# A change to a kernel

A Trainium2 kernel in raw Bass. Each change is traced through the code before it is run; then its result is given, and at the end why.

## The inputs

The reference program's inputs, by name, type and shape:

~~~text
x: float32 [128, 32, 256]
ctx_512: float32 [128, 257, 64]
L0_xattn_Wq: float32 [2048, 256]
L0_xattn_w_kc_q: float32 [16, 128, 192]
L0_xattn_w_kc_kv: float32 [16, 128, 64]
L0_xattn_W_qr: float32 [16, 192, 64]
L0_xattn_W_kr: float32 [16, 64, 64]
L0_xattn_Wo: float32 [256, 2048]
L0_attn_Wq: float32 [256, 1024]
L0_attn_Wk: float32 [256, 1024]
L0_attn_Wv: float32 [256, 2048]
L0_attn_Wg: float32 [256, 2048]
L0_attn_Ws: float32 [256, 1024]
L0_attn_Wo: float32 [2048, 256]
L0_attn_g_norm_weight: float32 [128]
L0_ffn_down_w: float32 [256, 128]
L0_ffn_down_b: float32 [128]
L0_ffn_up_w: float32 [128, 256]
L0_ffn_up_b: float32 [256]
L0_ffn_router_w: float32 [256, 8]
L0_ffn_router_b: float32 [8]
L0_ffn_shared_w1: float32 [128, 128]
L0_ffn_shared_b1: float32 [128]
L0_ffn_shared_w2: float32 [128, 128]
L0_ffn_shared_b2: float32 [128]
L0_ffn_core_w: float32 [256, 256]
L0_ffn_core_b: float32 [256]
L0_ffn_e0_w1: float32 [128, 128]
L0_ffn_e0_b1: float32 [128]
L0_ffn_e0_w2: float32 [128, 128]
L0_ffn_e0_b2: float32 [128]
L0_ffn_e1_w1: float32 [128, 256]
L0_ffn_e1_b1: float32 [256]
L0_ffn_e1_w2: float32 [256, 128]
L0_ffn_e1_b2: float32 [128]
L0_ffn_e2_w1: float32 [128, 384]
L0_ffn_e2_b1: float32 [384]
L0_ffn_e2_w2: float32 [384, 128]
L0_ffn_e2_b2: float32 [128]
L0_ffn_e3_w1: float32 [128, 512]
L0_ffn_e3_b1: float32 [512]
L0_ffn_e3_w2: float32 [512, 128]
L0_ffn_e3_b2: float32 [128]
L0_ffn_e4_w1: float32 [128, 128]
L0_ffn_e4_b1: float32 [128]
L0_ffn_e4_w2: float32 [128, 128]
L0_ffn_e4_b2: float32 [128]
L0_ffn_e5_w1: float32 [128, 256]
L0_ffn_e5_b1: float32 [256]
L0_ffn_e5_w2: float32 [256, 128]
L0_ffn_e5_b2: float32 [128]
L0_ffn_e6_w1: float32 [128, 384]
L0_ffn_e6_b1: float32 [384]
L0_ffn_e6_w2: float32 [384, 128]
L0_ffn_e6_b2: float32 [128]
L0_ffn_e7_w1: float32 [128, 512]
L0_ffn_e7_b1: float32 [512]
L0_ffn_e7_w2: float32 [512, 128]
L0_ffn_e7_b2: float32 [128]
~~~

## The kernel

This version passes the check below. Parts that the changes do not touch are left out, as marked.

~~~python
from contextlib import ExitStack
import numpy as np
import concourse.bass as bass
from concourse import mybir
F32 = mybir.dt.float32
F32R = mybir.dt.float32r
ALU = mybir.AluOpType
ACT = mybir.ActivationFunctionType
X = mybir.AxisListType.X
P = 128
B, S, D = 128, 32, 256
ROWS = B * S
NT = ROWS // P
BT = P // S
DC = D // P
EPS = 1e-5
L, H, HK, CD, CQ, R = 257, 16, 128, 64, 192, 64
# ... lines 18 to 22 left out
AH, DK, DV, M = 16, 64, 128, 64
GH = 4
NG = AH // GH
HID = [128, 256, 384, 512, 128, 256, 384, 512]
NE = len(HID)
# ... lines 28 to 32 left out
def until(eng, sem, count):
    if not (isinstance(count, int) and count <= 0):
        eng.wait_ge(sem, count)
# ... lines 36 to 43 left out
        def at(o):
            u = t + o
            if isinstance(u, int) and not 0 <= u < units:
                return None
            return u, (b + o) % group, i + (b + o) // group
# ... lines 49 to 60 left out
def row_statistics(sem, block, ctx, nc, stats, mean, rstd, half, tag, x_sb=None, x_loaded=()):
# ... lines 62 to 66 left out
    def _(dve):
        if x_sb is not None:
# ... lines 69 to 73 left out
            dve.wait_ge(stats_done, NT)
        dve.tensor_tensor(mean[:, :], stats[:, :, 1], stats[:, :, 4], ALU.add).then_inc(step_done, 1)
        dve.tensor_tensor(diff[:, :], stats[:, :, 1], stats[:, :, 4], ALU.subtract).then_inc(step_done, 1)
        dve.tensor_tensor(var[:, :], stats[:, :, 2], stats[:, :, 5], ALU.add).then_inc(step_done, 1)
        dve.wait_ge(step_done, 3)
        dve.tensor_scalar(mean[:, :], mean[:, :], 0.5, None, ALU.mult).then_inc(step_done, 1)
        dve.scalar_tensor_tensor(diff[:, :], diff[:, :], 0.25, diff[:, :], ALU.mult, ALU.mult).then_inc(step_done, 1)
        dve.tensor_scalar(var[:, :], var[:, :], 1.0 / D, EPS, ALU.mult, ALU.add).then_inc(step_done, 1)
        dve.wait_ge(step_done, 6)
        dve.tensor_tensor(var[:, :], var[:, :], diff[:, :], ALU.add).then_inc(var_done, 1)
    @block.gpsimd
    def _(pool):
        pool.wait_ge(var_done, 1)
        pool.tensor_tensor(rstd[:, :], var[:, :], half[:, 0:NT], ALU.pow).then_inc(rstd_done, 1)
def transposed_rows(nc, sem, x_sb, mean, rstd, ident, place, tag):
    RING = 4
    with ExitStack() as ctx:
# ... lines 91 to 95 left out
        def _(dve):
            def step(at):
                i, b, _ = at(0)
                until(dve, turn_done, i - RING + 1)
                dve.tensor_scalar(xn[:, b, :], x_sb[:, i, :], mean[:, bass.ds(i, 1)], rstd[:, bass.ds(i, 1)],
                                  ALU.subtract, ALU.mult).then_inc(xn_ready, 1)
# ... lines 102 to 113 left out
        def _(act):
            def step(at):
                i, b, _ = at(0)
                until(act, turn_done, i + 1)
                act.activation(place(i), turned[:, b, 0:D].rearrange("p (c b s) -> p c b s", c=DC, b=BT),
                               ACT.Copy).then_inc(place_done, 1)
            steps(act, step, NT, RING, 0, 0)
def fold_weights(nc, sem, w, hh, qmap, gmap, omap, tag, beside=None):
    with ExitStack() as ctx:
        def sb(name, shape):
            return ctx.enter_context(nc.sbuf_tensor(f"{tag}_{name}", shape, F32))
        def banks(name):
            return [ctx.enter_context(nc.psum_tensor(f"{tag}_{name}{k}", [P, 512], F32)) for k in range(2)]
# ... lines 127 to 129 left out
        loaded = [sem(f"{tag}_{n}_loaded") for n in ("q", "g", "o")]
# ... lines 131 to 137 left out
        def _(sp):
            sp.dma_start(wq[:, :, :], w["wq"][h0 * HK:(h0 + HH) * HK, :].rearrange("(h k) d -> k h d", k=HK)).then_inc(loaded[0], 16)
            sp.dma_start(wkq[:, :, :], w["wkq"][h0:h0 + HH].rearrange("h k q -> k h q")).then_inc(loaded[0], 16)
            sp.dma_start(wqr[:, :, :], w["wqr_t"][h0:h0 + HH].rearrange("h r q -> r h q")).then_inc(loaded[1], 16)
            sp.dma_start(wkr[:, :, :], w["wkr_t"][h0:h0 + HH].rearrange("h r d -> r h d")).then_inc(loaded[1], 16)
            sp.dma_start(wkv[:, :, :], w["wkv"][h0:h0 + HH].rearrange("h k d -> k h d")).then_inc(loaded[2], 16)
            sp.dma_start(wo[:, :, :], w["xwo_t"][h0 * HK:(h0 + HH) * HK, :].rearrange("(h k) d -> k h d", k=HK)).then_inc(loaded[2], 16)
        @block.tensor
        def _(pe):
            pe.wait_ge(loaded[0], 32)
            for h in range(HH):
# ... lines 149 to 154 left out
                if h == 0:
                    pe.wait_ge(loaded[1], 32)
                    pe.wait_ge(loaded[2], 32)
# ... lines 158 to 164 left out
                pe.matmul(o_ps[n][e:e + CD, 0:D], wkv[:, h, :], wo[:, h, :], start=True, stop=True).then_inc(product_done, 1)
        @block.scalar
        def _(act):
            for h in range(HH):
                n, e = h % 2, h % 2 * CD
                act.wait_ge(product_done, 3 * h + 1)
                act.activation(qmap[0][:, :, h, :], q_ps[n][0:QC, :].rearrange("p (c d) -> p c d", c=2), ACT.Copy).then_inc(q_copied, 1)
                act.wait_ge(product_done, 3 * h + 2)
                act.activation(gmap[:, :, h, :], g_ps[n][0:QC, 0:2 * CD].rearrange("p (c d) -> p c d", c=2), ACT.Copy).then_inc(g_copied, 1)
                act.wait_ge(product_done, 3 * h + 3)
                act.activation(omap[e:e + CD, h // 2, :], o_ps[n][e:e + CD, 0:D], ACT.Copy).then_inc(o_copied, 1)
# ... lines 176 to 181 left out
def make_queries(nc, sem, qmap, gmap, cos_q, sin_q, xnt, queries, tag):
    units = S // SG * NP
    with ExitStack() as ctx:
        def sb(name, shape):
            return ctx.enter_context(nc.sbuf_tensor(f"{tag}_{name}", shape, F32))
# ... lines 187 to 201 left out
        def _(act):
            def step(at):
                if at(2):
                    u, n, g = at(2)
                    for k in range(2):
# ... lines 207 to 209 left out
                        act.activation(half(turned_high, n, k), half(turned, n, k), ACT.Copy).then_inc(high_ready, 1)
                if at(1):
# ... lines 212 to 214 left out
                    act.activation(maps[n % 2][:, :, :, 0, :], map_ps[0][:, :, :, :], ACT.Copy).then_inc(map_copied[0], 1)
# ... lines 216 to 260 left out
        def _(pe):
            def step(at):
                if at(1):
# ... lines 264 to 266 left out
                    for e in range(2):
                        until(pe, map_copied[e], u)
                        for m in range(DC):
# ... lines 270 to 273 left out
                if at(0):
# ... lines 275 to 278 left out
                    for s in range(SG):
                        s_at = g * SG + s
                        for m in range(DC):
                            last = pe.matmul(query_ps[n % 2][:, s, :], maps[n % 2][:, m, s, :, :],
                                             xnt[:, m, bass.ds(s_at, 1), :], start=m == 0, stop=m == DC - 1)
                    last.then_inc(query_done, 1)
            steps(pe, step, units, NP, 1, 0)
def attend(nc, sem, w, x_sb, queries, omap, cos_k, sin_k, ident, tag, stats=None, ahead=()):
    with ExitStack() as ctx:
        def sb(name, shape):
            return ctx.enter_context(nc.sbuf_tensor(f"{tag}_{name}", shape, F32))
        def ps(name, shape):
            return ctx.enter_context(nc.psum_tensor(f"{tag}_{name}", shape, F32))
# ... lines 292 to 295 left out
        keys_high, keys_low, query_high, query_low = (
            [ctx.enter_context(nc.sbuf_tensor(f"{tag}_{name}{n}", shape, F32R)) for n in range(2)]
# ... lines 298 to 300 left out
        total = sb("total", [P, 2, 2])
# ... lines 302 to 312 left out
        names = ("cleared", "rows_cleared", "product", "swapped", "keys_ready",
                 "query0_high_ready", "query0_low_ready", "query1_high_ready", "query1_low_ready", "keys_low_ready", "keys_turned", "keys_t_ready", "scored", "peak_ready",
                 "padded", "weighed", "weights_turned", "weights_t0", "weights_t1", "summed", "inverted", "context_ready",
                 "context_turned", "context_t_ready", "projected", "added", "stats_done", "ahead_loaded")
# ... lines 317 to 321 left out
        def _(sp):
            sp.wait_ge(s["cleared"], 1)
            def step(at):
                if at(4):
                    u, n, g = at(4)
                    until(sp, s["product"], u - 3)
                    until(sp, s["swapped"], u - 3)
                    full = (LC - 1) * LN
# ... lines 330 to 336 stand in the diff
                last = pool.memset(raw[n][:, LC - 1, :], 0.0)
            last.then_inc(s["cleared"], 1)
            for t in keys:
                pool.memset(t[:, :, :, :], 0.0)
            for t in query_high + query_low:
# ... lines 342 to 344 left out
            def step(at):
# ... lines 346 to 351 left out
                if at(3):
# ... lines 353 to 356 left out
                    pool.tensor_tensor(direct[:, :, :], raw[n][:, :, :], cos_k[:, :, :], ALU.mult).then_inc(s["product"], 1)
                    pool.tensor_tensor(swap[:, :, 0:h], raw[n][:, :, h:CD], sin_k[:, :, 0:h], ALU.mult)
                    pool.tensor_tensor(swap[:, :, h:CD], raw[n][:, :, 0:h], sin_k[:, :, h:CD], ALU.mult).then_inc(s["swapped"], 1)
# ... lines 360 to 362 left out
                    for e in range(2):
                        last = pool.tensor_tensor(keys[n][0:LN, :, e, :], direct[:, :, :], swap[:, :, :], ALU.add)
# ... lines 365 to 367 left out
        def _(pe):
            def step(at):
# ... lines 370 to 382 left out
                if at(-2):
                    u, n, g = at(-2)
                    pe.wait_ge(s["context_ready"], u + 1)
                    pe.wait_ge(s["keys_low_ready"], min(u + 4, B) if isinstance(u, int) else u + 4)
# ... lines 387 to 406 left out
                if at(-2) and at(-2)[1] == BT - 1:
                    u, n, g = at(-2)
                    pe.wait_ge(s["context_t_ready"], u + 1)
                    pe.wait_ge(s["weighed"], min(u + 3, B) if isinstance(u, int) else u + 3)
                    for c in range(DC):
# ... lines 412 to 422 left out
                            last = pe.matmul(sum_ps[:, e * CD:(e + 1) * CD], weights_t[n % 2][:, e, c, :], keys[n][:, c, 0, :],
                                             start=c == 0, stop=c == LC - 1)
                    last.then_inc(s["summed"], 1)
            pe.wait_ge(s["padded"], 1)
            pe.wait_ge(s["rows_cleared"], 1)
# ... lines 428 to 435 stand in the diff
                if at(2):
                    u, n, g = at(2)
                    act.activation(of_pairs(query_high[n % 2][0:CD, 0, :]), queries[0:CD, :, :, bass.ds(u, 1)].rearrange("p a s o -> p a (s o)"),
                                   ACT.Copy).then_inc(s["query0_high_ready"], 1)
                if at(-2):
# ... lines 441 to 444 left out
                    act.activation(context_t[:, :, n, :], turn_ps[:, 0:P].rearrange("p (a s) -> p a s", a=NP), ACT.Copy).then_inc(s["context_t_ready"], 1)
                if at(2):
# ... lines 447 to 450 left out
                    act.activation(keys_high[n % 2][:, :], turn_ps[:, 0:LC * LN], ACT.Copy).then_inc(s["keys_t_ready"], 1)
                if at(0):
# ... lines 453 to 455 left out
                    act.activation(weights_t[n % 2][0:LN, 0, :, :], weight_ps[0:LN, 0, 0:LC * P].rearrange("p (c q) -> p c q", c=LC), ACT.Copy).then_inc(s["weights_t0"], 1)
                if at(1):
                    u, n, g = at(1)
                    act.wait_ge(s["peak_ready"], u + 1)
                    until(act, s["weights_turned"], u - 1)
                    until(act, s["inverted"], u - 1)
                    for e in range(2):
                        last = act.activation(weights[n % 2][:, e, 0:L], score_ps[n % 2][:, e, 0:L], ACT.Exp, bias=peak[:, n % 2, e:e + 1],
# ... lines 464 to 470 stand in the diff
                dve.memset(weights_t[n][:, :, :, :], 0.0)
                last = dve.memset(weights[n][:, :, L:LC * LN], 0.0)
            last.then_inc(s["padded"], 1)
            dve.wait_ge(s["padded"], 1)
            dve.wait_ge(s["rows_cleared"], 1)
            def step(at):
                if at(-1):
                    u, n, g = at(-1)
                    dve.wait_ge(s["weighed"], u + 1)
                    dve.reciprocal(inverse[:, n % 2, :], total[:, n % 2, :]).then_inc(s["inverted"], 1)
                if at(2):
                    u, n, g = at(2)
                    until(dve, s["scored"], u - 1)
                    mine = queries[CD:P, :, :, bass.ds(u, 1)].rearrange("p a s o -> p a (s o)")
                    dve.tensor_scalar(of_pairs(query_high[n % 2][CD:P, 1, :]), mine, 1.0, None, ALU.mult).then_inc(s["query1_high_ready"], 1)
                    dve.wait_ge(s["query1_high_ready"], u + 1)
                    dve.tensor_tensor(of_pairs(query_low[n % 2][CD:P, 1, :]), mine, of_pairs(query_high[n % 2][CD:P, 1, :].bitcast(F32)),
                                      ALU.subtract).then_inc(s["query1_low_ready"], 1)
                if at(1):
# ... lines 490 to 492 left out
                    dve.tensor_reduce(peak[:, n % 2, :], score_ps[n % 2][:, :, 0:L], X, ALU.max, negate=True).then_inc(s["peak_ready"], 1)
# ... lines 494 to 503 left out
                if at(-2) and at(-2)[1] == BT - 1:
                    u, n, g = at(-2)
                    dve.wait_ge(s["projected"], g + 1)
                    rows = x_sb[:, g, :].rearrange("p (c d) -> p c d", c=DC)
                    dve.tensor_tensor(rows, project_ps, rows, ALU.add).then_inc(s["added"], 1)
                    if stats is not None:
                        dve.wait_ge(s["added"], g + 1)
                if at(-1):
# ... lines 512 to 515 left out
                    dve.tensor_tensor(context[n % 2][:, :, :], sum_ps[:, 0:2 * CD].rearrange("p (e d) -> p e d", e=2),
                                      inverse[:, n % 2, :].unsqueeze(2).to_broadcast([P, 2, CD]), ALU.mult).then_inc(s["context_ready"], 1)
                if stats is not None and at(-2) and at(-2)[1] == BT - 1:
# ... lines 519 to 521 left out
def split_weights(sem, block, ctx, nc, w, raw, wo_split, norm_w, others, tag):
    wo = ctx.enter_context(nc.sbuf_tensor(f"{tag}_wo", [DV, AH, D], F32))
# ... lines 524 to 528 left out
    def _(sp):
        sp.dma_start(wo[:, :, :], w["awo"].rearrange("(h v) n -> v h n", v=DV)).then_inc(wo_loaded, 16)
        sp.dma_start(scaled[:, :], norm_w.rearrange("(v o) -> v o", o=1)).then_inc(wo_loaded, 16)
        for to, source in others:
            sp.dma_start(to[:, :, :], source.rearrange("(c p) n -> p c n", p=P)).then_inc(others_loaded, 16)
        sp.wait_ge(others_loaded, 16 * len(others))
    @block.gpsimd
    def _(pool):
        pool.wait_ge(wo_loaded, 32)
        pool.tensor_scalar(wo[:, :, :], wo[:, :, :], scaled[:, 0:1], 0.5, ALU.mult, ALU.mult).then_inc(wo_scaled, 1)
    @block.scalar
    def _(act):
        for k, (full, (high, low)) in enumerate(parts):
            if k == len(raw):
                act.wait_ge(wo_scaled, 1)
            act.activation(high[:, :, :], full[:, :, :], ACT.Copy).then_inc(high_ready, 1)
# ... lines 545 to 549 left out
def slot_attention(nc, sem, w, x_sb, mean, rstd, ident, mask, weights, wide, stats, tag="s"):
    units = NT * NG
    with ExitStack() as ctx:
        def sb(name, shape):
            return ctx.enter_context(nc.sbuf_tensor(f"{tag}_{name}", shape, F32))
        def ring(name, n, shape):
            return [sb(f"{name}{k}", shape) for k in range(n)]
        def ps(name, shape):
            return ctx.enter_context(nc.psum_tensor(f"{tag}_{name}", shape, F32))
        GK, GM, GV = GH * DK, GH * M, GH * DV
        wq, wk, ws, wv, wg, wo = weights
# ... lines 561 to 565 left out
        values, gate = carve(4), carve(4)
        qk = [t.rearrange("p (a j r) -> p a j r", a=2, j=2) for t in carve(2)]
        tanh, squares, heads = carve(3)
        first, second = (t.rearrange("p (e j r) -> p e j r", e=2, j=2) for t in carve(2))
        rows = sb("rows", [P, D])
        rows_t = sb("rows_t", [P, DC, P])
        rows_high, rows_low = (ctx.enter_context(nc.sbuf_tensor(f"{tag}_rows_{n}", [P, DC, P], F32R)) for n in ("high", "low"))
# ... lines 573 to 579 left out
        prob = sb("prob", [P, GM])
        total = ring("total", 2, [P, GH])
# ... lines 582 to 586 left out
        s_ps, qk_ps, vg_ps, out_ps = ps("s_ps", [P, 512]), ps("qk_ps", [P, 512]), ps("vg_ps", [P, 512]), ps("out_ps", [P, 512])
# ... lines 588 to 590 left out
        names = ("stats_done", "slots_high_ready", "slots_low_ready", "mask_exact_ready", "rows_high_ready", "rows_low_ready", "heads_high_ready", "heads_low_ready", "mask_ready", "power_ready",
                 "rows_ready", "rows_turned", "rows_t_ready", "s_done", "clipped_ready", "slots_ready",
                 "qk_done", "qk_ready", "v_done", "v_ready", "g_done", "tanh_ready", "gate_ready",
# ... lines 594 to 599 left out
        def upto(n):
            return min(n, units) if isinstance(n, int) else n
        def by_head(ap, width):
            return ap.rearrange("p (h k) -> p h k", k=width)
        def over(ap, width):
            return ap.unsqueeze(2).to_broadcast([P, GH, width])
        @block.gpsimd
        def _(pool):
            pool.memset(minus_half[:, :], -0.5).then_inc(s["power_ready"], 1)
            pool.wait_ge(s["power_ready"], 1)
            def step(at):
                if at(-1):
# ... lines 612 to 614 left out
                    pool.tensor_tensor(prob_z[:, :], prob[:, :], inv_z[n % 2][:, :], ALU.mult).then_inc(s["prob_z_ready"], 1)
# ... lines 616 to 621 left out
                    u, n, g = at(1)
                    pool.wait_ge(s["slots_high_ready"], u + 1)
                    until(pool, s["z_done"], u)
                    pool.tensor_tensor(slots_low[:, :], slots[n % 2][:, :], slots_high[:, :].bitcast(F32), ALU.subtract).then_inc(s["slots_low_ready"], 1)
                if at(2) and at(2)[1] == 0:
# ... lines 627 to 632 stand in the diff
        def _(pe):
            pe.wait_ge(s["mask_exact_ready"], 1)
            def step(at):
# ... lines 636 to 642 stand in the diff
                        last = pe.matmul(s_ps[:, 0:GM], rows_t[:, c, :], ws[:, c, n * GM:(n + 1) * GM], start=c == 0, stop=c == DC - 1)
                    last.then_inc(s["s_done"], 1)
                    until(pe, s["qk_ready"], u)
                    until(pe, s["heads_high_ready"], u - 3)
                    until(pe, s["heads_low_ready"], u - 3)
                    for a, weight in enumerate((wq, wk)):
                        for j in range(2):
                            for c in range(DC):
                                last = pe.matmul(qk_ps[:, (2 * a + j) * P:(2 * a + j + 1) * P],
                                                 weight[:, c, n * GK + j * P:n * GK + (j + 1) * P], rows_t[:, c, :],
                                                 start=c == 0, stop=c == DC - 1)
# ... lines 654 to 663 left out
                if at(0):
# ... lines 665 to 670 left out
                    pe.matmul(s_ps[:, 256:256 + GM], mask_exact[:, :], slots_low[:, :], start=True, stop=False)
                    pe.matmul(s_ps[:, 256:256 + GM], mask_exact[:, :], slots_high[:, :], start=False, stop=True).then_inc(s["z_done"], 1)
# ... lines 673 to 685 left out
                if at(1):
                    u, n, g = at(1)
                    until(pe, s["gate_ready"], u)
                    pe.wait_ge(s["rows_low_ready"], g + 1)
                    for c in range(DC):
                        last = split_product(pe, vg_ps[:, :], (rows_high[:, c, :], rows_low[:, c, :]),
                                             [half[:, c, n * GV:(n + 1) * GV] for half in wv], c == 0, c == DC - 1)
# ... lines 693 to 726 left out
                if at(2) and at(2)[1] == 0:
# ... lines 728 to 732 left out
                    last.then_inc(s["rows_turned"], 1)
# ... lines 734 to 755 left out
        def _(act):
            def step(at):
                if at(-1):
# ... lines 759 to 762 left out
                    act.activation(prob[:, :], ok[:, :], ACT.Exp).then_inc(s["prob_ready"], 1)
                if at(1):
# ... lines 765 to 767 left out
                    act.activation(qk[n % 2][:, :, :, :], qk_ps[:, :].rearrange("p (a j r) -> p a j r", a=2, j=2), ACT.Copy).then_inc(s["qk_ready"], 1)
# ... lines 769 to 777 left out
                if at(0):
# ... lines 779 to 781 left out
                    act.activation(slots_t[n % 2][:, :, :], slot_ps[:, 0:GM].rearrange("p (j r) -> p j r", j=2), ACT.Copy).then_inc(s["slots_t_ready"], 1)
                if at(1):
# ... lines 784 to 787 left out
                    act.activation(slots_high[:, :], slots[n % 2][:, :], ACT.Copy).then_inc(s["slots_high_ready"], 1)
                if at(1):
# ... lines 790 to 792 left out
                    act.activation(values[n][:, :], vg_ps[:, :], ACT.Copy).then_inc(s["v_ready"], 1)
                if at(-1):
# ... lines 795 to 797 left out
                    act.activation(prob_t[:, :, :], slot_ps[:, 0:GM].rearrange("p (j r) -> p j r", j=2), ACT.Copy).then_inc(s["prob_t_ready"], 1)
                if at(1):
                    u, n, g = at(1)
                    act.wait_ge(s["g_done"], u + 1)
                    until(act, s["gate_ready"], u)
                    act.activation(tanh[:, :], vg_ps[:, :], ACT.Tanh, scale=0.5).then_inc(s["tanh_ready"], 1)
# ... lines 804 to 810 stand in the diff
                    act.wait_ge(s["heads_turned"], u + 1)
                    until(act, s["projected"], u)
                    until(act, s["heads_low_ready"], u)
                    act.activation(heads_high[:, :, :], qk_ps[:, :].rearrange("p (h r) -> p h r", h=GH), ACT.Copy).then_inc(s["heads_high_ready"], 1)
            steps(act, step, units, NG, 2, 2)
        @block.vector
        def _(dve):
            dve.tensor_scalar(mask_exact[:, :], mask[:, :], 1.0, None, ALU.mult).then_inc(s["mask_exact_ready"], 1)
            dve.tensor_scalar(mask_q[:, :], mask[:, :], float(DK) ** -0.5, None, ALU.mult).then_inc(s["mask_ready"], 1)
            dve.wait_ge(s["mask_ready"], 1)
            def step(at):
                if at(-4) and at(-4)[1] == NG - 1:
                    dve.wait_ge(s["added"], at(-4)[2] + 1)
                if at(-1):
# ... lines 825 to 828 left out
                    dve.tensor_tensor(ok[:, :], slot_ps[:, 256:256 + GM], inv_z[n % 2][:, :], ALU.mult).then_inc(s["ok_ready"], 1)
                    dve.wait_ge(s["ok_ready"], u + 1)
                    dve.tensor_reduce(peak[:, :], by_head(ok[:, :], M), X, ALU.max).then_inc(s["peak_ready"], 1)
# ... lines 832 to 836 left out
                if at(1):
# ... lines 838 to 840 left out
                    dve.tensor_scalar(slots[n % 2][:, :], s_ps[:, 0:GM], -32.0, 32.0, ALU.max, ALU.min).then_inc(s["clipped_ready"], 1)
                if at(-1):
                    u, n, g = at(-1)
                    dve.wait_ge(s["prob_ready"], u + 1)
                    dve.tensor_reduce(total[n % 2][:, :], by_head(prob[:, :], M), X, ALU.add).then_inc(s["total_ready"], 1)
                if at(-2):
                    u, n, g = at(-2)
                    dve.wait_ge(s["total_ready"], u + 1)
                    dve.scalar_tensor_tensor(eps_sum[:, :], total[n % 2][:, :], EPS, total[n % 2][:, :], ALU.mult, ALU.mult).then_inc(s["eps_ready"], 1)
# ... lines 850 to 852 left out
                    dve.scalar_tensor_tensor(mean_sq[:, :], square_sum[:, :], 1.0 / DV, eps_sum[:, :], ALU.mult, ALU.add).then_inc(s["mean_sq_ready"], 1)
                if at(0):
# ... lines 855 to 857 left out
                    dve.tensor_tensor(first[:, :, :, :], pair_ps[:, :, 0:2 * P].rearrange("p e (j r) -> p e j r", j=2),
                                      mask_q[:, :].unsqueeze(1).unsqueeze(1).to_broadcast([P, 2, 2, P]), ALU.mult).then_inc(s["first_ready"], 1)
                    dve.wait_ge(s["z_done"], u + 1)
                    until(dve, s["prob_z_ready"], u - 1)
                    dve.reciprocal(inv_z[n % 2][:, :], s_ps[:, 256:256 + GM]).then_inc(s["inv_z_ready"], 1)
                if at(-2):
                    u, n, g = at(-2)
                    dve.wait_ge(s["root_ready"], u + 1)
                    dve.wait_ge(s["gate_ready"], u + 1)
                    until(dve, s["heads_turned"], u)
                    for h in range(GH):
# ... lines 869 to 883 stand in the diff
                    until(dve, s["head_done"], u)
                    dve.tensor_tensor(second[:, :, :, :], pair_ps[:, :, 0:2 * P].rearrange("p e (j r) -> p e j r", j=2),
                                      mask[:, :].unsqueeze(1).unsqueeze(1).to_broadcast([P, 2, 2, P]), ALU.mult).then_inc(s["second_ready"], 1)
                if at(-3) and at(-3)[1] == NG - 1:
                    u, n, g = at(-3)
                    dve.wait_ge(s["projected"], u + 1)
                    dve.tensor_tensor(x_sb[:, g, :], out_ps[:, 0:D], x_sb[:, g, :], ALU.add).then_inc(s["added"], 1)
                if at(3) and at(3)[1] == 0:
                    u, n, g = at(3)
                    until(dve, s["rows_turned"], g)
                    dve.tensor_scalar(rows[:, :], x_sb[:, g, :], mean[:, bass.ds(g, 1)], rstd[:, bass.ds(g, 1)],
                                      ALU.subtract, ALU.mult).then_inc(s["rows_ready"], 1)
            steps(dve, step, units, NG, 3, 4)
def route(nc, sem, w, rows_t, coef, mix, w2, b1, ident, experts_loaded, w1, w1_split, tag="r"):
    groups = NT // TG
    with ExitStack() as ctx:
        def sb(name, shape):
            return ctx.enter_context(nc.sbuf_tensor(f"{tag}_{name}", shape, F32))
# ... lines 902 to 913 stand in the diff
        b2_to = sb("b2_to", [NE + 1, NE + 2])
        gelu_b1 = sb("gelu_b1", [P, NCH])
        spread = sb("spread", [P, NCH, NE + 2])
        flat_ps = [ps(f"flat_ps{n}", [P, 512]) for n in range(2)]
        logit_ps = [ps(f"logit_ps{n}", [P, 512]) for n in range(2)]
        mix_ps = ps("mix_ps", [P, 512])
        names = ("loaded", "w1_high_ready", "w1_low_ready", "flat_done", "flat_ready", "logit_done", "logit_ready",
                 "w2_scaled", "chain", "shifted", "exp_done", "gap_ready", "ratio_done", "cleared", "gelu_done",
# ... lines 922 to 934 stand in the diff
        def _(pool):
            pool.memset(spread[:, :, :], 0.0).then_inc(s["cleared"], 1)
            pool.wait_ge(s["w1_high_ready"], 1)
            pool.tensor_tensor(w1_split[1][:, :, :], w1[:, :, :], w1_split[0][:, :, :].bitcast(F32), ALU.subtract).then_inc(s["w1_low_ready"], 1)
        @block.tensor
        def _(pe):
            pe.wait_ge(s["loaded"], 16 * 6)
            def step(at):
                if at(0):
                    u, n, g = at(0)
                    until(pe, s["flat_ready"], u - 1)
                    for c in range(DC):
                        last = pe.matmul(flat_ps[n][0:NE, :], router_w[:, c, :], rows_t[:, c, bass.ds(u * TG * P, TG * P)],
                                         start=c == 0, stop=c == DC - 1)
                    last.then_inc(s["flat_done"], 1)
                if at(-1):
# ... lines 951 to 953 left out
                    for k in range(TG):
                        last = pe.transpose(logit_ps[n][:, k * NE:(k + 1) * NE], flat[n][:, k, :], ident[0:NE, 0:NE])
# ... lines 956 to 958 left out
            pe.matmul(mix_ps[0:NE + 2, 0:FL], b2_to[:, :], b2[:, :], start=True, stop=False)
            for c in range(NCH):
                last = pe.matmul(mix_ps[0:NE + 2, 0:FL], spread[:, c, :], w2[:, c + 1, :], start=False, stop=c == NCH - 1)
            last.then_inc(s["mix_done"], 1)
        @block.scalar
        def _(act):
            act.wait_ge(experts_loaded, 48)
            act.activation(gelu_b1[:, :], b1[:, 1:NCH + 1], ACT.Gelu).then_inc(s["gelu_done"], 1)
            def step(at):
# ... lines 968 to 970 left out
                act.activation(flat[n][:, :, :], flat_ps[n][0:NE, :].rearrange("e (k r) -> e k r", k=TG), ACT.Copy).then_inc(s["flat_ready"], 1)
            steps(act, step, groups, 2, 0, 0, loop=False)
            act.activation(w1_split[0][:, :, :], w1[:, :, :], ACT.Copy).then_inc(s["w1_high_ready"], 1)
            act.wait_ge(s["shifted"], 1)
            act.activation(prob[:, :, :], logits[:, :, :], ACT.Exp).then_inc(s["exp_done"], 1)
# ... lines 976 to 978 left out
            act.activation(mix[:, :], mix_ps[0:NE + 2, 0:FL], ACT.Copy).then_inc(s["mix_ready"], 1)
        @block.vector
        def _(dve):
            link = [0]
            def then(ins):
                link[0] += 1
                ins.then_inc(s["chain"], 1)
                dve.wait_ge(s["chain"], link[0])
            dve.wait_ge(s["loaded"], 16 * 6)
            dve.wait_ge(experts_loaded, 48)
            dve.tensor_scalar(w2[:, 0, :], w2[:, 0, :], 0.1, None, ALU.mult).then_inc(s["w2_scaled"], 1)
            then(dve.scalar_tensor_tensor(router_b[:, :], cost[:, :], -COST_LAMBDA, router_b[:, :], ALU.mult, ALU.add))
            dve.wait_ge(s["gelu_done"], 1)
            dve.wait_ge(s["cleared"], 1)
            for c in range(NCH):
                e = CHUNK_EXPERT[c]
                dve.tensor_scalar(spread[:, c, e:e + 1], gelu_b1[:, c:c + 1], -1.0, None, ALU.mult)
            dve.tensor_copy(spread[:, :, NE], gelu_b1[:, :]).then_inc(s["spread_ready"], 1)
            def step(at):
                u, n, g = at(0)
                dve.wait_ge(s["logit_done"], u + 1)
                dve.tensor_tensor(logits[:, bass.ds(u * TG, TG), :], logit_ps[n][:, 0:TG * NE].rearrange("p (k e) -> p k e", e=NE),
                                  router_b[:, :].unsqueeze(1).to_broadcast([P, TG, NE]), ALU.add).then_inc(s["logit_ready"], 1)
            steps(dve, step, groups, 2, 0, 0, loop=False)
            dve.wait_ge(s["logit_ready"], groups)
            def each(ap):
                return ap.unsqueeze(2).to_broadcast([P, NT, NE])
            then(dve.tensor_reduce(peak[:, :], logits[:, :, :], X, ALU.max))
            dve.tensor_tensor(logits[:, :, :], logits[:, :, :], each(peak[:, :]), ALU.subtract).then_inc(s["shifted"], 1)
            dve.wait_ge(s["exp_done"], 1)
# ... lines 1009 to 1027 stand in the diff
            then(dve.reciprocal(g_first[:, :], total[:, :]))
            then(dve.tensor_tensor(g_second[:, :], ratio[:, :], g_first[:, :], ALU.mult))
            dve.tensor_tensor(is_first[:, :, :], is_first[:, :, :], each(g_first[:, :]), ALU.mult)
            dve.tensor_tensor(is_second[:, :, :], is_second[:, :, :], each(g_second[:, :]), ALU.mult)
            dve.memset(coef[:, :, NE + 1], 0.1)
            then(dve.tensor_tensor(coef[:, :, NE], g_first[:, :], g_second[:, :], ALU.add))
            then(dve.tensor_tensor(coef[:, :, 0:NE], is_first[:, :, :], is_second[:, :, :], ALU.add))
def experts(nc, sem, out, x_sb, rows_t, coef, mix, w1, w2, b1, dense, dense_loaded, ident, tag="e"):
    CH = NCH + 1
    TR = TG * P
    units = NT // TG * CH
    NEX = NE + 1
# ... lines 1040 to 1043 left out
    with ExitStack() as ctx:
        def sb(name, shape):
            return ctx.enter_context(nc.sbuf_tensor(f"{tag}_{name}", shape, F32))
        def ps(name):
            return ctx.enter_context(nc.psum_tensor(f"{tag}_{name}", [P, 512], F32))
# ... lines 1049 to 1052 left out
        gelu_x = sb("gelu_x", [P, DC, TR])
        coef_now = sb("coef_now", [P, TG, NE + 2])
        coef_t = sb("coef_t", [NE + 2, TG, P])
# ... lines 1056 to 1066 left out
        def _(sp):
# ... lines 1068 to 1071 left out
            steps(sp, step, NT // TG, 2, 0, 0)
            sp.wait_ge(s["stored"], 16 * NT // TG)
        @block.gpsimd
        def _(pool):
            pool.wait_ge(dense_loaded, 16 * len(dense))
            pool.tensor_tensor(bias[:, :], bias[:, :], bias2[:, :], ALU.add).then_inc(s["bias_ready"], 1)
            pool.wait_ge(s["bias_ready"], 1)
            pool.tensor_tensor(x_sb[:, :, :], x_sb[:, :, :], bias[:, :].unsqueeze(1).to_broadcast([P, NT, D]), ALU.add).then_inc(s["bias_added"], 1)
        @block.tensor
        def _(pe):
            pe.wait_ge(dense_loaded, 16 * len(dense))
            def step(at):
# ... lines 1084 to 1115 left out
                if at(-2) and at(-2)[1] == CH - 1:
# ... lines 1117 to 1119 left out
                    pe.wait_ge(s["gelu_h_ready"], min(g + 2, NT // TG) if isinstance(g, int) else g + 2)
# ... lines 1121 to 1147 left out
        def _(act):
            act.wait_ge(dense_loaded, 16 * len(dense))
            def step(at):
# ... lines 1151 to 1155 left out
                if at(3) and at(3)[1] == 0:
# ... lines 1157 to 1159 left out
                    act.activation(gelu_high[:, :], gelu_h[:, :], ACT.Copy).then_inc(s["gelu_high_ready"], 1)
# ... lines 1161 to 1173 left out
        def _(dve):
            dve.wait_ge(s["bias_added"], 1)
            def step(at):
# ... lines 1177 to 1199 left out
                if at(-2) and at(-2)[1] == CH - 1:
                    u, n, g = at(-2)
                    for r in range(2):
                        dve.wait_ge(s["out_done"], 2 * g + r + 1)
                        rows = x_sb[:, bass.ds(g * TG + 2 * r, 2), :]
                        dve.tensor_tensor(rows, (out_ps, h_ps)[r][:, :].rearrange("p (k d) -> p k d", k=2), rows, ALU.add).then_inc(s["x_ready"], 1)
                if at(8) and at(8)[1] == 0:
                    u, n, g = at(8)
                    until(dve, s["coef_turned"], g)
                    dve.tensor_scalar(coef_now[:, :, :], coef[:, bass.ds(g * TG, TG), :], 1.0, None, ALU.mult).then_inc(s["coef_ready"], 1)
                if at(5) and at(5)[1] == 0:
# ... lines 1211 to 1213 left out
                    dve.tensor_copy(coef_t[:, :, :], turn_ps[0:NE + 2, :].rearrange("p (k r) -> p k r", k=TG)).then_inc(s["coef_t_ready"], 1)
            steps(dve, step, units, CH, 8, 2)
CONSTANTS = {
    "ident": [P, P], "mask": [P, P], "minus_half": [P, NT],
# ... lines 1218 to 1221 left out
def perceiver_block(nc, w, out):
    with ExitStack() as ctx:
# ... lines 1224 to 1231 left out
        x_sb = ctx.enter_context(nc.sbuf_tensor("x_sb", [P, NT, D], F32))
        mean = ctx.enter_context(nc.sbuf_tensor("mean", [P, NT], F32))
        rstd = ctx.enter_context(nc.sbuf_tensor("rstd", [P, NT], F32))
        stats = ctx.enter_context(nc.sbuf_tensor("stats", [P, NT, 6], F32))
        const = {n: ctx.enter_context(nc.sbuf_tensor(n, shape, F32)) for n, shape in CONSTANTS.items()}
        ident, minus_half = const["ident"], const["minus_half"]
        wide = ctx.enter_context(nc.sbuf_tensor("wide", [P, DC * ROWS], F32))
        assert DC * ROWS == 2 * DC * AH * DV
        wv, wg = (wide[:, k * DC * AH * DV:(k + 1) * DC * AH * DV].rearrange("p (c n) -> p c n", c=DC) for k in range(2))
        with ExitStack() as one:
            def sb(name, shape):
                return one.enter_context(nc.sbuf_tensor(name, shape, F32))
            rotation = {n: sb(n, shape) for n, shape in ROTATIONS.items()}
            x_loaded, const_loaded = [sem(f"x_loaded{j}") for j in range(4)], sem("const_loaded")
            with nc.Block() as block:
                @block.sync
                def _(sp):
                    rows = w["x"].rearrange("b s d -> (b s) d").rearrange("(i p) d -> p i d", p=P)
                    q = NT // len(x_loaded)
# ... lines 1251 to 1253 left out
                def _(act):
                    for n, to in (const | rotation).items():
                        act.dma_start(to[:], w[n]).then_inc(const_loaded, 16)
                    act.wait_ge(const_loaded, 16 * len(const | rotation))
# ... lines 1258 to 1265 stand in the diff
                    if hh == 0:
                        fold_weights(nc, sem, w, hh, qmap, gmap, omap, f"f{hh}", beside=lambda block, ctx: row_statistics(
                            sem, block, ctx, nc, stats, mean, rstd, minus_half, "n1", x_sb, x_loaded))
                        transposed_rows(nc, sem, x_sb, mean, rstd, ident,
# ... lines 1270 to 1274 left out
                attend(nc, sem, w, x_sb, queries, omap, rotation["cos_k"], rotation["sin_k"], ident, f"a{hh}",
                       stats=stats if last else None, ahead=slot_weights if last else ())
        semaphores_end()
        with ExitStack() as rest:
            def sb(name, shape):
                return rest.enter_context(nc.sbuf_tensor(name, shape, F32))
            with ExitStack() as two:
                def halves(name, shape):
                    return [two.enter_context(nc.sbuf_tensor(f"{name}_{half}", shape, F32R)) for half in ("high", "low")]
                wv_split, wg_split, wo_split = halves("wv", [P, DC, AH * DV]), halves("wg", [P, DC, AH * DV]), halves("wo", [DV, AH, D])
                wq, wk, ws = (two.enter_context(nc.sbuf_tensor(n, [P, DC, AH * DK], F32)) for n in ("wq", "wk", "ws"))
                with ExitStack() as temporary, nc.Block() as block:
                    row_statistics(sem, block, temporary, nc, stats, mean, rstd, minus_half, "n2")
                    split_weights(sem, block, temporary, nc, w, [(wv, wv_split), (wg, wg_split)], wo_split, w["norm_w"],
# ... lines 1289 to 1293 left out
            dense = bias, bias2, down_w, down_b, core_w, up_w = (
                sb("bias", [P, D]), sb("bias2", [P, D]), sb("down_w", [P, DC, FL]), sb("down_b", [P, 1]),
                sb("core_w", [P, DC, D]), sb("up_w", [P, D]))
            experts_loaded, dense_loaded = sem("experts_loaded"), sem("dense_loaded")
            with ExitStack() as temporary, nc.Block() as block:
                row_statistics(sem, block, temporary, nc, stats, mean, rstd, minus_half, "n3")
                @block.sync
                def _(sp):
# ... lines 1302 to 1308 left out
                    sp.dma_start(bias[:, :], w["core_b"].partition_broadcast(P)).then_inc(dense_loaded, 16)
                    sp.dma_start(bias2[:, :], w["up_b"].partition_broadcast(P)).then_inc(dense_loaded, 16)
            rows_t = wide[:, :].rearrange("p (c r) -> p c r", c=DC)
            coef, mix = sb("coef", [P, NT, NE + 2]), sb("mix", [NE + 2, FL])
            transposed_rows(nc, sem, x_sb, mean, rstd, ident,
                            lambda i: rows_t[:, :, bass.ds(i * P, P)].rearrange("p c (b s) -> p c b s", b=BT), "t3")
            route(nc, sem, w, rows_t, coef, mix, w2, b1, ident, experts_loaded, w1, w1_split)
            experts(nc, sem, out, x_sb, rows_t, coef, mix, w1_split, w2, b1, dense, dense_loaded, ident)
def constants():
    f32 = np.float32
    def tables(length, dim):
        inv = f32(1.0) / np.power(f32(10000.0), np.arange(0, dim, 2, dtype=f32) / f32(dim))
        f = np.arange(length, dtype=f32)[:, None] * inv[None, :].astype(f32)
        return np.repeat(np.sin(f), 2, axis=-1), np.repeat(np.cos(f), 2, axis=-1)
    row = np.arange(P)
    sin_k, cos_k = (np.concatenate([a[:L], np.zeros((LC * LN - L, CD), f32)]).reshape(LC, LN, CD).transpose(1, 0, 2)
                    for a in tables(L, CD))
    sign = np.where(np.arange(CD) < CD // 2, f32(-1), f32(1))
    sin_q, cos_q = (a.reshape(S, 2, QC).transpose(2, 1, 0) for a in tables(S, CQ))
    out = {
        "ident": np.eye(P), "minus_half": np.full((P, NT), -0.5),
# ... lines 1330 to 1336 stand in the diff
    return {n: np.ascontiguousarray(a, dtype=f32) for n, a in out.items()}
def lay_out(i):
    names = ["shared"] + [f"e{e}" for e in range(NE)]
    return {
        "x": i["x"], "ctx": i["ctx_512"],
# ... lines 1342 to 1344 left out
        "awq": i["L0_attn_Wq"], "awk": i["L0_attn_Wk"], "aws": i["L0_attn_Ws"], "awv": i["L0_attn_Wv"],
        "awg": i["L0_attn_Wg"], "awo": i["L0_attn_Wo"], "norm_w": i["L0_attn_g_norm_weight"],
        **{n: i[f"L0_ffn_{n}"] for n in ("router_w", "router_b", "down_w", "down_b", "core_w", "core_b", "up_w", "up_b")},
        "w1": np.concatenate([i[f"L0_ffn_{e}_w1"] for e in names], axis=1),
        "b1": np.concatenate([i[f"L0_ffn_{e}_b1"] for e in names]).reshape(-1, P).T,
        "w2": np.concatenate([i[f"L0_ffn_{e}_w2"] for e in names]),
        "b2": np.stack([i[f"L0_ffn_{e}_b2"] for e in names[1:] + names[:1]]),
    }
def kernel(**inputs):
# ... lines 1354 to 1356 left out
    inputs = {n: np.asarray(a) for n, a in inputs.items()}
    arrays, w = {}, {}
    for name, a in {**lay_out(inputs), **constants()}.items():
        arrays[f"in_{name}"] = np.ascontiguousarray(a)
        w[name] = nc.dram_tensor(f"in_{name}", a.shape, F32, kind="ExternalInput").ap()
    out = nc.dram_tensor("out", [B, S, D], F32, kind="ExternalOutput").ap()
# ... lines 1363 to 1365 left out
~~~

## The check

Each version is built for the chip and then run in the instruction-level simulator with its race detector on. The run must end, and the outputs must be finite and agree with the reference within bounds. A version can fail by a data race, a semaphore race, a deadlock, NaN or inf, wrong values, a read of memory that it has not written, or a refusal by the build. The simulator fills memory that was never written with NaN and refuses most reads of bytes that still belong to an earlier tile. The race detector takes semaphore waits and drains, with what follows from them, as order. Queue order serves between TensorE's matmuls and transposes, except in the row-tile case below; on another engine it does not order a compute instruction's write after an earlier compute instruction's read, whatever the distance. It also counts as data races, when nothing orders them, two engines on one PSUM bank and 32-partition quadrant, reads included; two matmuls from different row tiles of one tiling mode into one bank and quadrant; and two Pool instructions in which different Q7 cores both read or both write the same 16 partitions, the cores being counted from each operand's start partition. A wait on an engine's compute instruction covers its earlier compute instructions. Most reads of SBUF or PSUM bytes last written under another tensor's name are refused, padding included.

## Change 1, to the kernel above

~~~diff
--- before.py
+++ after.py
@@ -330,7 +330,11 @@
                     kv = w["ctx"][bass.ds(u, 1), :, :]
                     sp.dma_start(raw[n][:, 0:LC - 1, :], kv[:, 0:full, :].rearrange("o (c p) d -> p (o c) d", p=LN)).then_inc(raw_loaded[n], 16)
                     sp.dma_start(raw[n][0:L - full, LC - 1, :], kv[:, full:L, :].rearrange("o p d -> p (o d)")).then_inc(raw_loaded[n], 16)
+                if at(0) and isinstance(at(0)[0], int) and at(0)[0] < len(ahead):
+                    to, source = ahead[at(0)[0]]
+                    sp.dma_start(to, source).then_inc(s["ahead_loaded"], 16)
             steps(sp, step, B, 4, 4, 0)
+            until(sp, s["ahead_loaded"], 16 * len(ahead))
         @block.gpsimd
         def _(pool):
             for n in range(4):
@@ -428,8 +432,6 @@
             steps(pe, step, B, 4, 2, 2)
         @block.scalar
         def _(act):
-            for to, source in ahead:
-                act.dma_start(to, source).then_inc(s["ahead_loaded"], 16)
             act.wait_ge(s["padded"], 1)
             act.wait_ge(s["rows_cleared"], 1)
             def step(at):
@@ -464,7 +466,6 @@
                                               accum_out=total[:, n % 2, e:e + 1])
                     last.then_inc(s["weighed"], 1)
             steps(act, step, B, 4, 2, 2)
-            until(act, s["ahead_loaded"], 16 * len(ahead))
         @block.vector
         def _(dve):
             for n in range(2):
@@ -627,6 +628,7 @@
                     u, n, g = at(2)
                     pool.wait_ge(s["rows_t_ready"], g + 1)
                     pool.wait_ge(s["rows_high_ready"], g + 1)
+                    pool.wait_ge(s["rows_high_ready"], g + 1)
                     pool.tensor_tensor(rows_low[:, :, :], rows_t[:, :, :], rows_high[:, :, :].bitcast(F32), ALU.subtract).then_inc(s["rows_low_ready"], 1)
             steps(pool, step, units, NG, 2, 2)
         @block.tensor
@@ -636,7 +638,6 @@
                 if at(1):
                     u, n, g = at(1)
                     pe.wait_ge(s["rows_t_ready"], g + 1)
-                    pe.wait_ge(s["rows_high_ready"], g + 1)
                     until(pe, s["inv_z_ready"], u - 1)
                     until(pe, s["clipped_ready"], u)
                     for c in range(DC):
@@ -804,7 +805,6 @@
                 if at(2) and at(2)[1] == 0:
                     u, n, g = at(2)
                     act.wait_ge(s["rows_turned"], g + 1)
-                    act.activation(rows_high[:, :, :], s_ps[:, 0:D].rearrange("p (c r) -> p c r", c=DC), ACT.Copy).then_inc(s["rows_high_ready"], 1)
                     act.activation(rows_t[:, :, :], s_ps[:, 0:D].rearrange("p (c r) -> p c r", c=DC), ACT.Copy).then_inc(s["rows_t_ready"], 1)
                 if at(-2):
                     u, n, g = at(-2)
@@ -869,15 +869,19 @@
                         col = slice(h * DV, (h + 1) * DV)
                         last = dve.scalar_tensor_tensor(heads[:, col], head_ps[:, col], root[:, h:h + 1], gate[n][:, col], ALU.mult, ALU.mult)
                     last.then_inc(s["heads_ready"], 1)
-                if at(1):
-                    u, n, g = at(1)
-                    dve.wait_ge(s["tanh_ready"], u + 1)
-                    dve.scalar_tensor_tensor(gate[n][:, :], tanh[:, :], 1.0, vg_ps[:, :], ALU.add, ALU.mult).then_inc(s["gate_ready"], 1)
                 if at(-2):
                     u, n, g = at(-2)
                     dve.wait_ge(s["heads_high_ready"], u + 1)
                     dve.tensor_tensor(heads_low[:, :, :], qk_ps[:, :].rearrange("p (h r) -> p h r", h=GH),
                                       heads_high[:, :, :].bitcast(F32), ALU.subtract).then_inc(s["heads_low_ready"], 1)
+                if at(1):
+                    u, n, g = at(1)
+                    dve.wait_ge(s["tanh_ready"], u + 1)
+                    dve.scalar_tensor_tensor(gate[n][:, :], tanh[:, :], 1.0, vg_ps[:, :], ALU.add, ALU.mult).then_inc(s["gate_ready"], 1)
+                if at(2) and at(2)[1] == 0:
+                    u, n, g = at(2)
+                    dve.wait_ge(s["rows_t_ready"], g + 1)
+                    dve.tensor_copy(rows_high[:, :, :], rows_t[:, :, :]).then_inc(s["rows_high_ready"], 1)
                 if at(-1):
                     u, n, g = at(-1)
                     dve.wait_ge(s["second_done"], u + 1)
@@ -902,12 +906,11 @@
         def ps(name, shape):
             return ctx.enter_context(nc.psum_tensor(f"{tag}_{name}", shape, F32))
         router_w, router_b, cost = sb("router_w", [P, DC, NE]), sb("router_b", [P, NE]), sb("cost", [P, NE])
-        lower = sb("lower", [P, NE, NE])
+        falling = sb("falling", [P, NE])
         flat = [sb(f"flat{n}", [NE, TG, P]) for n in range(2)]
         logits, prob = sb("logits", [P, NT, NE]), sb("prob", [P, NT, NE])
         peak, total, inverse = (sb(n, [P, NT]) for n in ("peak", "total", "inverse"))
-        above, same = sb("above", [P, NT, NE, NE]), sb("same", [P, NT, NE, NE])
-        rank, is_first, is_second, picked = (sb(n, [P, NT, NE]) for n in ("rank", "is_first", "is_second", "picked"))
+        is_first, is_second = sb("is_first", [P, NT, NE]), sb("is_second", [P, NT, NE])
         p_first, p_second, gap, ratio, g_first, g_second = (
             sb(n, [P, NT]) for n in ("p_first", "p_second", "gap", "ratio", "g_first", "g_second"))
         b2 = sb("b2", [NE + 1, FL])
@@ -922,13 +925,12 @@
                  "spread_ready", "mix_done", "mix_ready")
         s = {n: sem(f"{tag}_{n}") for n in names}
         block = ctx.enter_context(nc.Block())
-        shape4 = [P, NT, NE, NE]
         @block.sync
         def _(sp):
             sp.dma_start(router_w[:, :, :], w["router_w"].rearrange("(c p) e -> p c e", p=P)).then_inc(s["loaded"], 16)
             for t, n in ((router_b, "router_b"), (cost, "cost")):
                 sp.dma_start(t[:, :], w[n].partition_broadcast(P)).then_inc(s["loaded"], 16)
-            sp.dma_start(lower[:, :, :], w["lower"].partition_broadcast(P)).then_inc(s["loaded"], 16)
+            sp.dma_start(falling[:, :], w["falling"].partition_broadcast(P)).then_inc(s["loaded"], 16)
             sp.dma_start(b2[:, :], w["b2"]).then_inc(s["loaded"], 16)
             sp.dma_start(b2_to[:, :], w["b2_to"]).then_inc(s["loaded"], 16)
         @block.gpsimd
@@ -1009,19 +1011,14 @@
             then(dve.tensor_reduce(total[:, :], prob[:, :, :], X, ALU.add))
             then(dve.reciprocal(inverse[:, :], total[:, :]))
             then(dve.tensor_tensor(prob[:, :, :], prob[:, :, :], each(inverse[:, :]), ALU.mult))
-            mine = prob[:, :, :].unsqueeze(3).to_broadcast(shape4)
-            other = prob[:, :, :].unsqueeze(2).to_broadcast(shape4)
-            dve.tensor_tensor(above[:, :, :, :], other, mine, ALU.is_gt)
-            then(dve.tensor_tensor(same[:, :, :, :], other, mine, ALU.is_equal))
-            then(dve.tensor_tensor(same[:, :, :, :], same[:, :, :, :], lower[:, :, :].unsqueeze(1).to_broadcast(shape4), ALU.mult))
-            then(dve.tensor_tensor(above[:, :, :, :], above[:, :, :, :], same[:, :, :, :], ALU.add))
-            then(dve.tensor_reduce(rank[:, :, :], above[:, :, :, :], X, ALU.add))
-            dve.tensor_scalar(is_first[:, :, :], rank[:, :, :], 0.0, None, ALU.is_equal)
-            then(dve.tensor_scalar(is_second[:, :, :], rank[:, :, :], 1.0, None, ALU.is_equal))
-            then(dve.tensor_tensor(picked[:, :, :], prob[:, :, :], is_first[:, :, :], ALU.mult))
-            then(dve.tensor_reduce(p_first[:, :], picked[:, :, :], X, ALU.add))
-            then(dve.tensor_tensor(picked[:, :, :], prob[:, :, :], is_second[:, :, :], ALU.mult))
-            then(dve.tensor_reduce(p_second[:, :], picked[:, :, :], X, ALU.add))
+            for best, p_best in ((is_first, p_first), (is_second, p_second)):
+                then(dve.tensor_reduce(p_best[:, :], prob[:, :, :], X, ALU.max))
+                then(dve.tensor_tensor(best[:, :, :], prob[:, :, :], each(p_best[:, :]), ALU.is_equal))
+                then(dve.tensor_tensor(best[:, :, :], best[:, :, :], falling[:, :].unsqueeze(1).to_broadcast([P, NT, NE]), ALU.mult))
+                then(dve.tensor_reduce(total[:, :], best[:, :, :], X, ALU.max))
+                then(dve.tensor_tensor(best[:, :, :], best[:, :, :], each(total[:, :]), ALU.is_equal))
+                if best is is_first:
+                    then(dve.scalar_tensor_tensor(prob[:, :, :], best[:, :, :], -2.0, prob[:, :, :], ALU.mult, ALU.add))
             dve.tensor_tensor(gap[:, :], p_second[:, :], p_first[:, :], ALU.subtract).then_inc(s["gap_ready"], 1)
             dve.wait_ge(s["ratio_done"], 1)
             then(dve.tensor_scalar(total[:, :], ratio[:, :], 1.0, None, ALU.add))
@@ -1258,8 +1255,7 @@
             xnt = wide[:, :].rearrange("p (c s b) -> p c s b", c=DC, s=S)
             queries = sb("queries", [P, NP, S, B])
             gmap, omap = sb("gmap", [QC, 2, HH, CD]), sb("omap", [P, NP, D])
-            slot_weights = [(to, w[n].rearrange("(c p) n -> p c n", p=P))
-                            for n, to in (("awv", wv), ("awg", wg))]
+            slot_weights = [(to[:, c, :], w[n][c * P:(c + 1) * P, :]) for n, to in (("awv", wv), ("awg", wg)) for c in range(DC)]
             for hh in range(2):
                 with ExitStack() as half:
                     qmap = [half.enter_context(nc.sbuf_tensor(f"qmap{hh}_{part}", [QC, 2, HH, D], F32R)) for part in ("high", "low")]
@@ -1330,7 +1326,7 @@
         "mask": (row[:, None] // S == row[None, :] // S) & (row[:, None] <= row[None, :]),
         "cos_k": cos_k, "sin_k": sin_k * sign, "cos_q": cos_q,
         "cost": [2 * FL * h for h in HID],
-        "lower": np.tril(np.ones((NE, NE)), -1),
+        "falling": np.arange(NE, 0, -1),
         "b2_to": [[float(k == NE + (e == NE)) for k in range(NE + 2)] for e in range(NE + 1)],
         "sin_q": np.stack([sin_q[:, 1], -sin_q[:, 0]], axis=1),
     }
~~~

### Trace

1. Hunks in order.
- `attend` sp: up to `len(ahead)` DMAs move to the sync queue, guarded by `isinstance(at(0)[0], int)`; sync now ends with `until(sp, s["ahead_loaded"], 16 * len(ahead))`.
- `attend` act: the DMAs and the closing wait leave.
- `slot_attention` pool: a second identical `rows_high_ready` wait.
- PE: its `rows_high_ready` wait goes.
- act: its write of `rows_high` from `s_ps` goes.
- dve: `gate` moves behind `heads_low`; a `tensor_copy` of `rows_t` into `rows_high` follows.
- `route`: `lower`, `above`, `same`, `rank`, `picked` go; `falling` [128, 8] and a two-pass top-2 loop arrive.
- `perceiver_block`: `slot_weights` becomes four per-`c` entries.
- constants: `falling` = 8..1.

2. Ahead DMAs, shapes. `DC` = 2, so there are 2 x 2 = 4 entries. `to[:, c, :]` is [128, 2048] and `w[n][c * P:(c + 1) * P, :]` is [128, 2048]. Together they cover the rows that the `(c p) n -> p c n` form covered. For `hh` = 0, `ahead=()` and the closing count is 0, so `until` issues nothing. For the last half the count is 64, all four increments come from sync, and the full total is awaited; no smaller count on this semaphore is awaited in the printed lines.

3. Are all four issued? The guard needs `u` = 0, 1, 2, 3 to be Python ints, so trips t = 0..3 must be peeled from the dynamic loop. The body of `steps` is largely left out. With lead 4 and lag 0 (`steps(sp, step, B, 4, 4, 0)`) a loop starting at t = 0 would skip them and the wait for 64 would hang. Indirect evidence exists in `transposed_rows`: `until(dve, turn_done, i - RING + 1)` has counts -3..0 at i = 0..3, and `until` drops a nonpositive count only for an int. Its ACT partner uses `steps(act, step, NT, RING, 0, 0)`. That form makes sense when the first group of four is unrolled even at lag 0. The DVE call itself is not printed, so this stays the main residue. Later int trips have `u` >= 4 and issue nothing.

4. Do these DMAs overwrite live data? `wv` and `wg` view `wide`, as does `xnt`. `xnt` is read by the matmuls in `make_queries`, and the old code wrote the same bytes from this same `attend` block at its very start. The new issue is later: at t = 0 sync has first waited `cleared`, then `product` >= 1 for `u` = 4. The queue's last instruction waits for 64 before the block ends, so `split_weights` reads landed data under the same name, `wide`.

5. `rows_high`, read after write. DVE waits `rows_t_ready` >= g+1, copies, and increments `rows_high_ready`. Pool waits for that and then forms `rows_low`. PE lost its direct wait; does any PE read precede it? The S matmul uses `rows_t` and `ws`; the printed QK matmuls use `rows_t`. The split product on `rows_high` sits right behind `pe.wait_ge(s["rows_low_ready"], g + 1)`, and Pool increments that only after its `rows_high_ready` wait. The chain DVE -> Pool -> PE holds. The rest of the QK code (654 to 663) is not shown.

6. `s_ps` after the lost wait. The old wait also kept the S matmul off ACT's `rows_high` read. That read is gone; ACT's remaining read for `rows_t` is covered by `pe.wait_ge(s["rows_t_ready"], g + 1)`. DVE now reads SBUF, so no new PSUM access arises.

7. Write after read. Group 0: DVE copies at t = -2. Group 1: at t = 2, at(2) is unit 4 and at(1) is unit 3, the last reader of group 0. PE runs the at(1) products, then the transposes that raise `rows_turned` to 2; ACT waits 2, writes `rows_t`, raises `rows_t_ready` to 2; DVE waits 2 and overwrites `rows_high`. A wait covers PE's earlier reads, and Pool's read of the old `rows_high` was awaited by PE through `rows_low_ready`. For the new DVE read of `rows_t`, ACT's next overwrite follows the same path: DVE -> Pool -> PE -> `rows_turned`. Ordered.

8. Does the moved gate deadlock? At step t DVE now waits `heads_high_ready` before `gate`. ACT reaches `heads_high` after `tanh` and `rows_t`. `tanh` needs `gate_ready` >= u, the previous unit's gate. PE's printed gate wait, `until(pe, s["gate_ready"], u)`, is also the previous one. `rows_t` needs `rows_turned`, based on rows made in DVE's step t-1 at at(3). `heads_high` needs `heads_turned`, which follows `heads_ready`, issued earlier by DVE. No printed wait requires this step's gate before `heads_high`. Part of PE is unseen (693 to 755).

9. Does the late `rows_high` deadlock? Pool's `rows_low` is the last item of its step, so nothing DVE needs this step is behind it. PE needs `rows_low` only in the next step. `vg_ps`: DVE's gate still waits `tanh_ready`, and PE still waits for the gate before the next V product, so bank sharing is unchanged.

10. Operand legality. `tensor_copy` reads fp32 SBUF and writes the F32R tensor, [128, 2, 128] both sides. The kernel's other DVE F32R writes use `tensor_scalar`; the Trainium skill lists a cast as an ordinary VectorE operation, but does not say how float32r is rounded. If no bits were dropped, `rows_low` would be zero, which costs accuracy; nothing printed indicates that.

11. `route` loads: `router_w`, `router_b`, `cost`, `falling`, `b2`, `b2_to` make six, matching `16 * 6`. `falling` is 1-D like `cost`, and broadcasts to [128, 8]. Allocations shrink.

12. `route` arithmetic. Pass one: max, equality, times 8..1, max into `total`, equality. On a tie at experts 2 and 5 the weights are 6 and 3, so expert 2 wins, as the old `lower` rank did. Nonmatches are 0 while `total` >= 1. Then `prob` drops by 2 at the winner, so pass two finds the second with its value untouched. Each link waits through `then`, including the reuse of `total`, whose earlier sum was consumed by `inverse`. The later `ratio + 1.0` rewrites `total`, and `gap` reads awaited values.

13. Weighing. No printed line gives a certain fault. The riskiest new access is PE's read of `rows_high`, closed by the `rows_low_ready` wait. The main doubt is the int guard for t = 0..3, which would hang if the first group were not unrolled. The forecast is a pass.

Verdict before the run: it passes the check (chance of passing: 82 in 100).

### Result

The version passed the check.

## Why change 1 passed

A near version failed with a data race:

~~~text
PsumBankConflict: PSUM bank conflict (core 0): Activation READ(s_s_ps) and the earlier DVE READ(s_s_ps) both use PSUM bank 0, partitions 0-31, and nothing orders them: the earlier instruction is DVE instruction #2637 and engine Activation is only synchronized with DVE instructions through #2636.
Prior Instruction I-7957 : DVE TensorCopy wait:S[s_rows_turned]>=1 out=[dt.float32r@s_rows_high_set:[[256, 128], [1, 256]]] in=[dt.float32@s_s_ps_set:[[512, 128], [1, 256]]]  update:S[s_rows_high_ready]++1
[cut]
~~~

From that version to this one:

~~~diff
--- before.py
+++ after.py
@@ -639,5 +639,4 @@
                     u, n, g = at(1)
                     pe.wait_ge(s["rows_t_ready"], g + 1)
-                    pe.wait_ge(s["rows_high_ready"], g + 1)
                     until(pe, s["inv_z_ready"], u - 1)
                     until(pe, s["clipped_ready"], u)
@@ -871,8 +870,4 @@
                         last = dve.scalar_tensor_tensor(heads[:, col], head_ps[:, col], root[:, h:h + 1], gate[n][:, col], ALU.mult, ALU.mult)
                     last.then_inc(s["heads_ready"], 1)
-                if at(2) and at(2)[1] == 0:
-                    u, n, g = at(2)
-                    dve.wait_ge(s["rows_turned"], g + 1)
-                    dve.tensor_copy(rows_high[:, :, :], s_ps[:, 0:D].rearrange("p (c r) -> p c r", c=DC)).then_inc(s["rows_high_ready"], 1)
                 if at(-2):
                     u, n, g = at(-2)
@@ -884,4 +879,8 @@
                     dve.wait_ge(s["tanh_ready"], u + 1)
                     dve.scalar_tensor_tensor(gate[n][:, :], tanh[:, :], 1.0, vg_ps[:, :], ALU.add, ALU.mult).then_inc(s["gate_ready"], 1)
+                if at(2) and at(2)[1] == 0:
+                    u, n, g = at(2)
+                    dve.wait_ge(s["rows_t_ready"], g + 1)
+                    dve.tensor_copy(rows_high[:, :, :], rows_t[:, :, :]).then_inc(s["rows_high_ready"], 1)
                 if at(-1):
                     u, n, g = at(-1)
~~~

The easiest place to break was the move of the `rows_high` write from ACT to DVE. In the near version DVE waited for `s["rows_turned"]` and read `s_ps[:, 0:D]`; ACT waits for the same count and reads the same bank for `rows_t`. Neither waited for the other. The message names that pair: a DVE TensorCopy that reads `s_s_ps` behind `S[s_rows_turned]>=1`, and an Activation read of bank 0. The deciding rule, stated by the check and by the Trainium skill's PSUM page, is that two engines on one bank and quadrant collide, two reads included.

Here DVE runs `dve.wait_ge(s["rows_t_ready"], g + 1)` and copies from `rows_t`, which is SBUF. ACT is then the only reader of `s_ps` for the turned rows, and PE's `pe.wait_ge(s["rows_t_ready"], g + 1)` keeps the S matmul behind that read. So PE can drop its `rows_high_ready` wait. Its later use of `rows_high` stands behind `pe.wait_ge(s["rows_low_ready"], g + 1)`, which Pool raises only after its own `rows_high_ready` wait. The overwrite for the next group follows `rows_turned`, then `rows_t_ready`, so PE's and Pool's earlier reads are done.

On a chip. No chip run of this version is shown, and a pass in the simulator leaves that open.

The trace in hindsight. The forecast was right. Steps 5 to 7 decided it: the `rows_low_ready` chain covers PE, and DVE's `rows_high` copy reads `rows_t`, not `s_ps`. Step 6 says "no new PSUM access arises", the point on which the near version failed. One statement is false: step 10 says that the kernel's other DVE F32R writes use `tensor_scalar`, but in `attend` DVE also writes the F32R `query_low` with `dve.tensor_tensor`. The forecast does not depend on it. The pass settles step 3's open doubt: the wait for 64 is met, so all four ahead DMAs were issued; that step rested on the left-out body of `steps`. Steps 8 and 9 rested partly on unseen PE lines, and the run ended without deadlock. Step 10's doubt about float32r rounding in `tensor_copy` is settled only as far as the build accepting it and the values staying within bounds in the simulator.

To carry over. When a copy out of PSUM moves to another engine, check whether the old engine still reads that bank and quadrant behind the same semaphore: two reads by two engines need an order too, unless the moved copy reads the SBUF result behind its ready count.
